# A change to a kernel

A Trainium2 kernel in raw Bass. Each change is traced through the code before it is run; then its result is given, and at the end why.

## The inputs

From the reference program:

~~~python
kernel_name = 'mk_gnn_preln_d4_gnn_r16_098c9e'
~~~

The reference program's inputs, by name, type and shape:

~~~text
x: float32 [3125, 256]
src: int32 [103125]
dst: int32 [103125]
edge_weight: float32 [103125]
L0_gnn_W1: float32 [256, 256]
L0_gnn_W2: float32 [256, 256]
L0_gnn_b: float32 [256]
L1_gnn_W: float32 [256, 256]
L1_gnn_b: float32 [256]
L1_gnn_W1: float32 [256, 256]
L1_gnn_b1: float32 [256]
L1_gnn_W2: float32 [256, 256]
L1_gnn_b2: float32 [256]
L2_gnn_W0: float32 [256, 256]
L2_gnn_b0: float32 [256]
L2_gnn_W1: float32 [256, 256]
L2_gnn_b1: float32 [256]
L2_gnn_gamma: float32 [256]
L2_gnn_beta: float32 [256]
L3_gnn_W: float32 [256, 256]
L3_gnn_attn_l: float32 [4, 64]
L3_gnn_attn_r: float32 [4, 64]
~~~

## The kernel

This version passes the check below. Parts that the changes do not touch are left out, as marked.

~~~python
import concourse.bass as bass
from concourse import mybir
import math
from contextlib import ExitStack
F32 = mybir.dt.float32
I32 = mybir.dt.int32
BF16 = mybir.dt.bfloat16
F32R = mybir.dt.float32r
ALU = mybir.AluOpType
ACT = mybir.ActivationFunctionType
AX = mybir.AxisListType
P = 128
N = 3125
D = 256
NT = -(-N // P)
NP = NT * P
E = 103125
EC = -(-E // P)
EP = EC * P
SH = 64
WS = 3 * SH
SB = 8
G = 26
NG = EC // G
GS = 8
# ... lines 26 to 34 stand in the diff
LONG = 8
CELLS = NP * NP
TAIL = 24
KF = EP + EC
MANY = 256
LN_EPS = 1e-5
H = 4
HD = D // H
FW = HD + 1
def skewed(eng, n, main, late=None, begun=False):
    late = late or (lambda k, s, r: None)
    if not begun:
        main(0, 0, 0)
    with eng.Fori(0, (n - 1) // 2) as i:
        main(2 * i + 1, 1, i)
        late(2 * i, 0, i)
        main(2 * i + 2, 0, i + 1)
        late(2 * i + 1, 1, i)
    if n % 2 == 0:
        main(n - 1, 1, n // 2 - 1)
        late(n - 2, 0, n // 2 - 1)
        late(n - 1, 1, n // 2 - 1)
    else:
        late(n - 1, 0, n // 2)
# ... lines 59 to 72 left out
class Chain:
    def __init__(self, eng, sem):
        self.eng, self.sem, self.n, self.rounds = eng, sem, 0, 0
    def do(self, ins):
        self.n += 1
        ins.then_inc(self.sem, 1)
    def after(self):
        self.eng.wait_ge(self.sem, self.rounds + self.n)
    def run(self, n, per, tile):
        start = self.n
        def counted(k, s, r):
            self.n, self.rounds = start, k * per
            tile(k, s, r)
            assert self.n - start == per, self.n - start
        skewed(self.eng, n, counted)
# ... lines 88 to 94 stand in the diff
        if name not in sems:
            sems[name] = ctx.enter_context(nc.semaphore(name))
        return sems[name]
# ... lines 98 to 104 stand in the diff
        counts_t = nc.dram_tensor("counts_t", [NT, P, NT, P], BF16)
        x1 = nc.dram_tensor("x_kept", [P, NT, D], F32)
        psum = ctx.enter_context(nc.psum_tensor("psum", [P, 8, 512], F32))
        xs = sb("xs", [P, NT, D])
        hx = sb("hx", [P, NT, D + 1])
        ident = sb("ident", [P, P])
# ... lines 111 to 117 left out
        shared = Shared()
        shared.most = sb("most", [P, 1])
# ... lines 120 to 123 left out
            ch.after()
        def aggregate_stats(ch):
            for t in range(NT):
                ch.do(ch.eng.bn_aggr(mv[:, t, :], stats[:, t, :]))
# ... lines 128 to 133 stand in the diff
        shared.counts, shared.counts_b, shared.counts_t, shared.x1 = counts, counts_b, counts_t, x1
        shared.psum, shared.xs = psum, xs
        shared.hx, shared.ident, shared.rso = hx, ident, rso
        shared.dinv, shared.rstd, shared.shift = dinv, rstd, shift
        shared.stats = stats
        shared.mv, shared.eps, shared.layernorm_stats = mv, eps, layernorm_stats
        shared.aggregate_stats, shared.sems = aggregate_stats, sems
        big = sb("big", [P, NT * H * FW])
        small = sb("small", [P, 4 * D])
        shared.big, shared.small = big, small
        shared.acc = big[:, 0:2 * NP].rearrange("p (o s) -> p o s", o=2)
        shared.wz = small[:, 0:2 * D].rearrange("p (c o) -> p c o", c=2)
        shared.wo = small[:, 2 * D:4 * D].rearrange("p (c o) -> p c o", c=2)
        shared.bz = sb("bz", [P, 2])
        phase_edges_and_l0(nc, sem, sb, shared)
        phase_l123(nc, sem, sb, shared, out)
def phase_edges_and_l0(nc, sem, sb, a):
    psum, xs, hx, ident, rso, dinv = a.psum, a.xs, a.hx, a.ident, a.rso, a.dinv
    rstd, shift, mv, eps = a.rstd, a.shift, a.mv, a.eps
    table, keyflat = a.table.ap(), a.keyflat.ap()
# ... lines 154 to 156 left out
    with ctx:
        def buf(name, shape, dt=F32):
            return sb(name, shape, dt, ctx)
        def pieces(flat, *shapes):
            at, got = 0, []
            for dt, *shape in shapes:
                n = -(-math.prod(shape) * (2 if dt == BF16 else 4) // 4)
                assert at + n <= flat.shape[-1], (at, n, flat.shape)
                t = flat[:, at:at + n]
                t = t if dt == F32 else t.bitcast(dt)
                names = "abcd"[:len(shape)]
                got.append(t.rearrange(f"p ({' '.join(names)}) -> p {' '.join(names)}", **dict(zip(names, shape))))
                at += n
            return got
        tk = buf("tk", [P, 2, NT, P, 2])
        zero = tk[:, 1, :, :, :].rearrange("p j d c -> p (j d c)")
# ... lines 173 to 176 left out
        wt = region[:, 2, :].rearrange("p (j s) -> p j s", j=NT)
        srci, ahead, key, fl, sent, red = pieces(
            region[:, :, :].rearrange("p a n -> p (a n)"), (I32, EC), (I32, 4 * EC),
# ... lines 180 to 190 stand in the diff
        ewt = buf("ewt", [P, EC])
        col = buf("l1col", [P, 10])
        bc = buf("bc", [P, 2, D])
        idxT = buf("idxT", [P, EC], I32)
        valT = buf("valT", [P, EC, 2])
        io = buf("io", [P, P])
        identb = buf("identb", [P, P], BF16)
        zbb = buf("zbb", [P, 512], BF16)
        st = buf("st", [P, 6])
        sti = buf("sti", [1, 1], I32)
        gmm = buf("gmm", [GR * NGS, 2])
        ends, endi = buf("ends", [1, 2, NGS]), buf("endi", [1, 2, NGS], I32)
# ... lines 203 to 215 left out
        away, flat = e1[:, :].rearrange("p (s e) -> p s e", s=2), sq[:, 0:P]
# ... lines 217 to 222 left out
        ranks = g1[0:1, 0:NGS]
        st1, mv1 = buf("st1", [P, 6]), buf("mv1", [P, 2])
        ln1 = buf("ln1", [P, 4])
# ... lines 226 to 239 stand in the diff
        block = ctx.enter_context(nc.Block())
# ... lines 241 to 255 stand in the diff
            eng.dma_start(wl1, a.w1[0:2 * D, :].rearrange("(c p) o -> p c o", p=P)).then_inc(sem("ld3"), 16)
            eng.dma_start(wo[:, :, :], a.w1[2 * D:3 * D, :].rearrange("(c p) o -> p c o", p=P)).then_inc(sem("ld3"), 16)
# ... lines 258 to 270 stand in the diff
            def load(k, s, r):
                eng.wait_ge(sem("tv"), 7 * k + 7)
                eng.sem_inc(sem("pass"), 1)
                eng.wait_ge(sem("ct"), k + 1)
                eng.sem_inc(sem("pass"), 1)
                eng.wait_ge(sem("wt"), k + 1)
                eng.sem_inc(sem("pass"), 1)
# ... lines 278 to 283 left out
                eng.sem_inc(sem("pass"), 1)
# ... lines 285 to 297 left out
        def _(eng):
            made = [0]
            def do(ins):
# ... lines 301 to 324 stand in the diff
                    eng.wait_ge(sem("cleared"), tiles)
                    eng.sem_inc(sem("pass"), 1)
# ... lines 327 to 333 stand in the diff
                        rests += 1
                    eng.indirect_dma_start(out=table, out_offset=bass.IndirectOffsetOnAxis(idxT[:, c:c + 1], 0),
                                           in_=valT[:, c, :], in_offset=None).then_inc(sem(f"scat{n % 2}"), 16)
                    if n and c == min(EC - 1, GS * g + (6 if n < NGS - 3 else 2)):
                        finish(n - 1)
            finish(NGS - 1)
        @block.vector
# ... lines 341 to 350 stand in the diff
            after()
            do(eng.tensor_reduce(st[:, 0:3], fl, AX.X, ALU.max))
            after()
            do(eng.tensor_tensor(st[:, 3:4], st[:, 0:1], st[:, 2:3], ALU.max))
            do(eng.tensor_scalar(st[:, 4:5], st[:, 1:2], float(LONG), None, ALU.mult))
            after()
            do(eng.scalar_tensor_tensor(out=st[:, 5:6], in0=st[:, 3:4], scalar=float(EP // SH + 1), in1=st[:, 4:5],
# ... lines 358 to 386 stand in the diff
                do(eng.tensor_copy(ends[:, :, :], endi[:, :, :]))
# ... lines 388 to 395 stand in the diff
                def equal(m, b):
                    out = eq[:, m % 2, :, :].rearrange("p f (j e) -> p f j e", j=SB)
                    eng.wait_ge(sem("we"), 8 * (c * blocks + b) + m + 1)
                    eng.wait_ge(sem("ef"), 8 * (c * blocks + b) + m + 1)
                    eng.tensor_tensor(out, kbp[:, s, :].unsqueeze(1).unsqueeze(1).to_broadcast([P, 2, SB, P]),
                                      overlap(win[:, s, :, SB * m:SB * m + P]), ALU.is_equal).then_inc(sem("eq"), 1)
                def weigh(m, b):
                    eng.wait_ge(sem("eq"), 8 * (c * blocks + b) + m + 1)
                    eng.wait_ge(sem("wf"), 8 * (c * blocks + b) + m + 1)
                    eng.tensor_tensor(many(wF[:, m % 2, :]), many(eq[:, m % 2, 0, :]),
                                      overlap(ewp[:, s, SB * m:SB * m + P]), ALU.mult).then_inc(sem("we"), 1)
                eng.wait_ge(sem(f"base{s}"), 32 * (c // 2) + 32)
                with eng.Fori(0, blocks) as b:
                    eng.wait_ge(sem(f"inp{s}"), (c // 2) * blocks + b + 1)
                    equal(0, b)
                    for m in range(1, SH // SB):
                        equal(m, b)
                        weigh(m - 1, b)
# ... lines 414 to 422 stand in the diff
                    do(eng.tensor_reduce(red[:, i, :], p.rearrange("p (j e) -> p e j", j=512 // P), AX.X, ALU.add))
                after()
                do(eng.scalar_tensor_tensor(out=red[:, 0, :], in0=red[:, 0, :], scalar=1.0, in1=away[:, s, :], op0=ALU.min, op1=ALU.mult))
                do(eng.tensor_tensor(red[:, 2, :], red[:, 2, :], ewb[:, s, :], ALU.add))
                after()
# ... lines 428 to 445 stand in the diff
            do(eng.tensor_copy(lob, t1))
            do(eng.tensor_copy(hib, t0))
            after()
            tile_k = io[0:1, 0:NT].unsqueeze(2).to_broadcast([1, NT, NGS])
# ... lines 450 to 473 left out
            eng.wait_ge(sem("io2"), 1)
            def onehot(g, s, r):
                cols = lambda t: t[:, bass.ds(G * g, G)].unsqueeze(1)
                if not (isinstance(g, int) and g == 0):
                    eng.wait_ge(sem("hfree"), g)
                eng.tensor_tensor(hlo[:, s, :, :], cols(lob).to_broadcast([P, P, G]), io2, ALU.is_equal).then_inc(sem("hot"), 1)
# ... lines 480 to 511 left out
            after()
            eng.sem_inc(sem("scaled"), 1)
            eng.wait_ge(sem("fold"), 1)
            do(eng.tensor_copy(wz[:, :, :].rearrange("p c o -> p (c o)"), pwz))
# ... lines 516 to 522 stand in the diff
            after()
            eng.sem_inc(sem("ab"), 2)
            eng.sem_inc(sem("af"), 3)
            ch2 = Chain(eng, sem("dve2"))
            begun = ch.n
            def step(cur, prev, last=False):
# ... lines 529 to 537 left out
                def itself(w):
                    eng.tensor_tensor(w, w, ident[:, :], ALU.add).then_inc(sem("diag"), 1)
# ... lines 540 to 574 left out
                if cur:
# ... lines 576 to 591 left out
                    eng.sem_inc(sem("pass"), 1)
                    do(eng.bn_stats(st1[:, :], row(xs, at)))
                    after()
                    eng.sem_inc(sem("pass"), 1)
# ... lines 596 to 609 left out
                    assert ch.n == begun + 13, ch.n - begun
                if last:
                    own()
            overlapped(eng, step)
# ... lines 614 to 620 stand in the diff
                eng.dma_start(d.rearrange("(p c) -> p c", p=w), sent[0:w, :]).then_inc(sem("flat"), 16)
            eng.wait_ge(sem("key"), 1)
            eng.dma_start(kf(keyflat[KF:KF + EP]), key).then_inc(sem("flat"), 16)
# ... lines 624 to 636 stand in the diff
                    eng.wait_ge(sem(f"free{s}"), (c // 2) * blocks + b + 1)
                    for to, t, off in ((win[:, s, 0, :], keyflat, SH * b + (KF + e + 1)),
                                       (win[:, s, 1, :], keyflat, (KF + e - SH) - SH * b),
                                       (ewin[:, s, :], a.ew, SH * b + (e + 1))):
                        eng.dma_start(to[:, 0:P + SH - 1], window(t, off)).then_inc(sem(f"win{s}"), 16)
                    eng.wait_ge(sem(f"base{s}"), 32 * (c // 2) + 32)
# ... lines 643 to 651 stand in the diff
            eng.activation(shift[:, :], mv[:, :, 1], ACT.Sqrt, bias=eps[:, :]).then_inc(sem("stat_r"), 1)
            eng.wait_ge(sem("stat_r"), 2)
            eng.activation(od2[:, 0, :], od2[:, 1, :], ACT.Sqrt).then_inc(sem("stat_r"), 1)
            eng.sem_inc(sem("ct"), 2)
            eng.sem_inc(sem("wt"), 2)
            eng.wait_ge(sem("scaled"), 1)
            for t in range(NT):
# ... lines 659 to 665 stand in the diff
                w = min(4, NT - 4 * g)
                eng.wait_ge(sem("tc"), 7 * k + g + 1)
                if g == 0 and not (isinstance(k, int) and k == 0):
# ... lines 669 to 671 left out
            def normal(k, to):
# ... lines 673 to 677 left out
                eng.sem_inc(sem("pass"), 1)
                eng.activation(to[:, :], xs[:, bass.ds(tile_at(k), 1), :].rearrange("p a d -> p (a d)"), ACT.Relu,
                               bias=ln1[:, 3:4], scale=ln1[:, 2:3]).then_inc(sem("g1"), 1)
            def step(cur, prev, last=False):
# ... lines 682 to 696 left out
                eng.sem_inc(sem("pass"), 1)
                eng.dma_start(counts[bass.ds(at, 1), :, :, :].rearrange("a p j d -> (a p) j d"), cs).then_inc(sem("cs_out"), 16)
# ... lines 699 to 705 left out
                eng.sem_inc(sem("pass"), 1)
                eng.dma_start(counts_t[:, :, bass.ds(at, 1), :].rearrange("j p k s -> p (j k) s"), ct).then_inc(sem("ct_out"), 16)
# ... lines 708 to 713 left out
                eng.sem_inc(sem("pass"), 1)
                eng.dma_start(counts_b[bass.ds(at, 1), :, :, :].rearrange("a p j d -> (a p) j d"), cb).then_inc(sem("cb_out"), 16)
# ... lines 716 to 723 left out
        @block.tensor
        def _(eng):
            mm = lambda o, l, r_, st, sp: eng.matmul(o, l, r_, start=st, stop=sp, skip_group_check=True)
# ... lines 727 to 733 stand in the diff
                def same(m, b):
                    eng.wait_ge(sem("eq"), 8 * (c * blocks + b) + m + 1)
                    for f, p in ((0, pF), (1, pB)):
                        for h in range(SB * P // 512):
                            last = mm(p, identb[:, :], eq[:, m % 2, f, 512 * h:512 * h + 512], False, False)
                    last.then_inc(sem("ef"), 1)
                def weights(m, b):
                    eng.wait_ge(sem("we"), 8 * (c * blocks + b) + m + 3)
                    for h in range(SB * P // 512):
                        last = mm(pW, ident[:, :], wF[:, m % 2, 512 * h:512 * h + 512], False, False)
                    last.then_inc(sem("wf"), 1)
                first = zeros(True, False)
                if c == 0:
                    first[1].then_inc(sem("ef"), 2)
                    first[2].then_inc(sem("wf"), 2)
                with eng.Fori(0, blocks) as b:
                    same(0, b)
                    for m in range(1, SH // SB):
                        same(m, b)
# ... lines 753 to 769 stand in the diff
                for c in range(G):
                    last = mm(ph, hlo[:, s, :, c], hhi[:, s, :, :, c].rearrange("p a n -> p (a n)"), False, False)
                last.then_inc(sem("hfree"), 1)
            skewed(eng, NG, degrees)
            mm(ph, identb[:, :], zbb[:, 0:4 * NT], False, True).then_inc(sem("deg"), 1)
            eng.wait_ge(sem("ld3"), 96)
            for m in range(2):
                for c in range(2):
                    mm(pwz[:, m * D:(m + 1) * D], wl1[:, c, m * P:(m + 1) * P], wl1[:, 2 + c, :], c == 0, c == 1)
            for m in range(2):
# ... lines 780 to 786 stand in the diff
                    o = (j - 4 * g) * P
                    last = eng.transpose(pC[:, g % 3, o:o + P], tk[:, s, j, :, 0], ident[:, :])
                last.then_inc(sem("tc"), 1)
# ... lines 790 to 844 left out
            eng.wait_ge(sem("cols"), QB)
# ... lines 846 to 849 left out
def phase_l12(nc, sem, sb, a, f):
    psum, xs, hx, ident = a.psum, a.xs, a.hx, a.ident
    flat2 = lambda t: t.rearrange("p a d -> p (a d)")
    with ExitStack() as ctx:
# ... lines 854 to 860 left out
        first = lambda g: min(4 * g, 3 * g + 4)
# ... lines 862 to 864 left out
        rows = lambda t: min(P, N - t * P)
# ... lines 866 to 890 left out
        w3, at, prod = buf("l3w", [P, 2, D + 2 * H]), buf("l3at", [P, 2, D]), buf("l3prod", [P, 2, D])
# ... lines 892 to 895 left out
        pT3, pF = psum[:, 4:6, 0:D], psum[:, 6:8, 0:D + 2 * H]
# ... lines 897 to 899 left out
        def _(eng):
            eng.dma_start(w[:, :, :], a.w2.rearrange("(c p) o -> p c o", p=P)).then_inc(s_("par"), 16)
            eng.dma_start(b1[:, :], a.vecs[3:4, :].to_broadcast([P, D])).then_inc(s_("par"), 16)
            eng.dma_start(col[:, :], a.cols).then_inc(s_("par"), 16)
            for n in range(NQ * JC):
# ... lines 905 to 912 left out
                if n == 2 * NB:
                    eng.wait_ge(m_("x"), (NT + 1) // 2)
                    eng.dma_start(a.x1.ap(), xs[:, :, :]).then_inc(s_("kept"), 16)
                if n == NB:
                    eng.dma_start(w3[:, :, 0:D], a.w3.rearrange("(c p) o -> p c o", p=P)).then_inc(s_("par3"), 16)
                    for i in range(2):
                        eng.dma_start(at[:, i, :], a.vecs[6 + i:7 + i, :].to_broadcast([P, D])).then_inc(s_("par3"), 16)
# ... lines 920 to 924 left out
        def _(eng):
            eng.wait_ge(s_("edge"), 1)
            eng.partition_all_reduce(f.edges[:, :], f.edge[:, :], P, bass.bass_isa.ReduceOp.max).then_inc(s_("edges"), 1)
        @block.scalar
        def _(eng):
# ... lines 930 to 935 left out
            def columns_of(n):
                for i, two in pairs_of(n):
                    eng.wait_ge(m_("T"), 2 * n + i + 1)
                    w = len(two) * P
                    eng.activation(acc[:, :, over(two)], pA[:, 0:2 * w].rearrange("p (c s) -> p c s", c=2), ACT.Copy).then_inc(m_("hT"), 1)
            def first_normal(n):
# ... lines 942 to 945 left out
                for t in tiles(n):
                    eng.activation(hx[:, t, 0:D], xs[:, t, :], ACT.Relu, bias=sh[:, t:t + 1], scale=rs[:, t:t + 1]).then_inc(m_("hx"), 1)
# ... lines 948 to 974 left out
            def feats(t):
                eng.wait_ge(s_("F"), t + 1)
                eng.activation(f.ftx[:, t, :, 0:HD], pF[:, t % 2, 0:D].rearrange("p (h d) -> p h d", h=H), ACT.Copy)
                eng.activation(f.sc[:, t, :], pF[:, t % 2, D:D + 2 * H], ACT.Copy).then_inc(s_("sc"), 1)
# ... lines 979 to 985 left out
            for g in range(NQ):
                eng.wait_ge(s_("ln"), g + 1)
                for i, t in enumerate(tiles(g)):
                    if t >= NH:
                        eng.wait_ge(s_("T3"), t - NH + 1)
                    eng.activation(h3[:, t % NH, :], xs[:, t, :], ACT.Relu, bias=sh[:, t:t + 1], scale=rs[:, t:t + 1]).then_inc(s_("h"), 1)
# ... lines 992 to 1002 left out
        def _(eng):
            mm = lambda o, l, r_, st, sp: eng.matmul(o, l, r_, start=st, stop=sp, skip_group_check=True)
# ... lines 1005 to 1061 left out
            for n in range(NQ * JC):
                g, j0 = n // JC, JC * (n % JC)
                cols = len(batch(g)) * P
# ... lines 1065 to 1283 left out
def l2_exact(nc, sem, sb, a, f):
    psum, xs, hx, ident = a.psum, a.xs, a.hx, a.ident
    flat2 = lambda t: t.rearrange("p a d -> p (a d)")
    with ExitStack() as ctx:
# ... lines 1288 to 1294 left out
        rows = lambda t: min(P, N - t * P)
# ... lines 1296 to 1306 left out
        w3, at, prod = buf("l3xw", [P, 2, D + 2 * H]), buf("l3xat", [P, 2, D]), buf("l3xprod", [P, 2, D])
# ... lines 1308 to 1312 left out
        pT3, pF = psum[:, 4:6, 0:D], psum[:, 6:8, 0:D + 2 * H]
# ... lines 1314 to 1380 left out
        def _(eng):
            mm = lambda o, l, r_, st, sp: eng.matmul(o, l, r_, start=st, stop=sp, skip_group_check=True)
# ... lines 1383 to 1402 left out
            for n in range(NQ * JC):
                g, j0 = n // JC, JC * (n % JC)
                cols = real(g)
# ... lines 1406 to 1578 left out
RANGES = [(0, 7), (7, 6), (13, 6), (19, 6), (19, 3), (22, 3)]
# ... lines 1580 to 1625 left out
    def sem(name):
        if name not in sems:
            sems[name] = ctx.enter_context(nc.semaphore(name))
        return sems[name]
    return sem
def cleared(nc, handles):
# ... lines 1632 to 1638 left out
    def sem(name):
        if name not in sems:
            sems[name] = left.pop()
        return sems[name]
    return sem
def l3_fast(nc, sem, sb, a, f, out):
    psum, xs, hx, ident = a.psum, a.xs, a.hx, a.ident
# ... lines 1646 to 1648 left out
    with ExitStack() as ctx:
# ... lines 1650 to 1667 left out
        pieces = lambda r: [(0, width(r))] if width(r) <= 512 else [(0, half(r)), (half(r), width(r))]
        span = lambda r: slice(RANGES[r][0], RANGES[r][0] + RANGES[r][1])
        ROWS_AT, TURN_AT, DIVIDE_AT, FINISH_AT, STORE_AT = 6, 3, 6, 10, 16
        WIDE_AT = (17, 20)
        block = ctx.enter_context(nc.Block())
        @block.sync
        def _(eng):
# ... lines 1675 to 1681 left out
            for p, (i, r) in enumerate(PASSES):
                t0, nt = RANGES[r]
                for k in range(NT):
# ... lines 1685 to 1694 left out
                    if p + 1 < len(PASSES) and k in WIDE_AT:
                        i2, r2 = PASSES[p + 1]
                        h, lo, n2 = 2 * i2 + WIDE_AT.index(k), RANGES[r2][0] * P, RANGES[r2][1] * P
# ... lines 1698 to 1853 left out
def l3_tail(nc, sem, sb, a, out):
    xs, o = a.xs, a.hx[:, :, 0:D]
    s_ = lambda n: sem("l3t_" + n)
    with ExitStack() as ctx:
# ... lines 1858 to 1881 left out
        def _(eng):
            full = lambda t0, t1: eng.dma_start(out[t0 * P:t1 * P, :].rearrange("(t p) d -> p t d", p=P), xs[:, t0:t1, :])
            for c, t in enumerate(parts):
                eng.wait_ge(s_("x"), c + 1)
                full(t.start, min(t.stop, NT - 1)).then_inc(s_("out"), 16)
            eng.dma_start(out[(NT - 1) * P:N, :], xs[0:N - (NT - 1) * P, NT - 1, :]).then_inc(s_("out"), 16)
            eng.wait_ge(s_("out"), 16 * (len(parts) + 1))
def l3_general(nc, sem, sb, a, ftx, sc, sc02, rr):
    psum, hx, ident = a.psum, a.hx, a.ident
    rows = nc.dram_tensor("rows", [2 * H, NP], F32)
# ... lines 1892 to 1894 left out
    with ExitStack() as ctx:
# ... lines 1896 to 1903 left out
        x1, x2, some = buf("x1", [P, NT, H]), buf("x2", [P, NT, H]), buf("some", [P, NT, H])
# ... lines 1905 to 1908 left out
        def _(eng):
            eng.wait_ge(s_("rtook"), 2 + 7)
            eng.dma_start(rows.ap(), rsb[:, :]).then_inc(s_("rows"), 16)
            eng.wait_ge(s_("rows"), 16)
            for h in range(H):
                eng.dma_start(a1[:, h, :], rows.ap()[h:h + 1, :].to_broadcast([P, NP])).then_inc(s_("a1"), 16)
# ... lines 1915 to 1924 left out
        def _(eng):
            eng.sem_inc(s_("mb"), 1)
            def mask(k, s, r):
                eng.wait_ge(s_(f"cm{s}"), 16 * r + 16)
                eng.wait_ge(s_("top"), k + 1)
                eng.sem_inc(s_("pass"), 1)
                eng.tensor_scalar(mb[:, s, :], cm[:, s, :, :].rearrange("p j s -> p (j s)"), 0.0, -BIG,
                                  ALU.is_equal, ALU.mult).then_inc(s_("mb"), 1)
            skewed(eng, NT, mask)
        @block.vector
        def _(eng):
# ... lines 1936 to 1938 left out
            def reduce(k, s, r):
# ... lines 1940 to 1942 left out
                eng.sem_inc(s_("pass"), 1)
                for h in range(H):
# ... lines 1945 to 1947 left out
                    eng.sem_inc(s_("pass"), 1)
                eng.tensor_copy(flat2(top[:, bass.ds(k, 1), :]), mx[:, s, :]).then_inc(s_("top"), 1)
# ... lines 1950 to 1973 left out
    with ExitStack() as ctx:
# ... lines 1975 to 1987 left out
        def _(eng):
            def head(h, u, i):
# ... lines 1990 to 1993 left out
                def load(cur, prev):
                    if cur:
                        k, s, half = cur
                        eng.wait_ge(s_("pm"), NT * h + k + (2 if isinstance(k, int) else 1))
# ... lines 1998 to 2002 left out
        def _(eng):
            def head(h, u, i):
                def step(cur, prev):
                    if cur:
                        k, s, half = cur
                        eng.wait_ge(s_(f"rb{u}"), 32 * i + 32)
                        eng.wait_ge(s_("mm"), NT * h + k + (4 if isinstance(k, int) else 1))
                        eng.activation(t4[:, s, :], rb[:, u, 0, :], ACT.Identity,
                                       bias=flat2(sc[:, bass.ds(k, 1), bass.ds(h, 1)])).then_inc(s_("t1"), 1)
# ... lines 2012 to 2018 left out
        def _(eng):
            eng.sem_inc(s_("ev"), 2)
            eng.sem_inc(s_("pm"), 2)
            def head(h, u, i):
# ... lines 2023 to 2038 left out
                eng.wait_ge(s_("mm"), NT * h + NT + 4)
# ... lines 2040 to 2055 left out
        def _(eng):
            eng.sem_inc(s_("mm"), 4)
            def head(h, u, i):
                def step(cur, prev):
                    if cur:
# ... lines 2061 to 2068 left out
                        last.then_inc(s_("mm"), 1)
                ring4(eng, step)
            heads(eng, head)
def kernel(**inp):
# ... lines 2073 to 2076 left out
    g = {k: np.asarray(v) for k, v in inp.items()}
    a = {}
    a["x"] = g["x"]
# ... lines 2080 to 2088 stand in the diff
                                                     "L2_gnn_beta")]).reshape(10, P).T.copy()
    a["w0"] = np.concatenate([g["L0_gnn_W1"], g["L0_gnn_W2"]])
    a["w1"] = np.concatenate([g["L1_gnn_W"].T, g["L1_gnn_W1"], g["L1_gnn_W2"]])
    a["w2"] = np.concatenate([g["L2_gnn_W0"].T, g["L2_gnn_W1"].T])
# ... lines 2093 to 2098 left out
~~~

## The check

Each version is built for the chip and then run in the instruction-level simulator with its race detector on. The run must end, and the outputs must be finite and agree with the reference within bounds. A version can fail by a data race, a semaphore race, a deadlock, NaN or inf, wrong values, a read of memory that it has not written, or a refusal by the build. The simulator fills memory that was never written with NaN and refuses most reads of bytes that still belong to an earlier tile.

## Change 1, to the kernel above

~~~diff
--- before.py
+++ after.py
@@ -26,9 +26,11 @@
 GR = 1
 NGS = -(-EC // GS)
 GROWS = -(-GR * NGS // 8) * 8
-QB = -(-EC // P)
-SPACING = [(0, 28, 1), (112, 224, 2), (336, 448, 4), (448, 560, 3), (672, EC, 2)]
-assert NG * G == EC and P % GS == 0 and SH % SB == 0
+S0 = EC % P
+QB = 1 + EC // P
+FWN = SH + S0 + SH
+FIRST_CODE, LATER_CODE = 28, 112
+assert NG * G == EC and P % GS == 0 and SH % SB == 0 and GR == 1
 ENDS, ENDS_AT = 3, 48
 ORDER = [*range(ENDS_AT), *range(NGS - ENDS, NGS), *range(ENDS_AT, NGS - ENDS)]
 TURNS = {NT - 3: NT - 1, NT - 2: NT - 3, NT - 1: NT - 2}
@@ -88,7 +90,7 @@
         self.n, self.rounds = start + n * per, 0
 class Shared:
     pass
-def build(nc, x_in, src, dst, ew, iota, spot, dstg, vecs, cols, w0, w1, w2, w3, out):
+def build(nc, x_in, src, dst, ew, first, firstw, iota, spot, dstg, vecs, cols, w0, w1, w2, w3, out):
     ctx = ExitStack()
     sems = {}
     def sem(name):
@@ -98,7 +100,7 @@
     with ctx:
         def sb(name, shape, dt=F32, c=ctx):
             return c.enter_context(nc.sbuf_tensor(name, shape, dt))
-        table = nc.dram_tensor("table", [CELLS + EP, 2], F32)
+        table = nc.dram_tensor("table", [CELLS + EP + P * P, 2], F32)
         keyflat = nc.dram_tensor("keyflat", [KF + 2 * EP + TAIL * EC], F32)
         counts = nc.dram_tensor("counts", [NT, P, NT, P], F32)
         counts_b = nc.dram_tensor("counts_b", [NT, P, NT, P], BF16)
@@ -128,6 +130,7 @@
             ch.after()
         shared.x_in, shared.src, shared.dst = x_in, src, dst
         shared.ew, shared.iota, shared.spot, shared.dstg = ew, iota, spot, dstg
+        shared.first, shared.firstw = first, firstw
         shared.vecs, shared.cols, shared.w0 = vecs, cols, w0
         shared.w1, shared.w2, shared.w3 = w1, w2, w3
         shared.table, shared.keyflat = table, keyflat
@@ -180,11 +183,13 @@
             (F32, EC), (F32, 3, EC), (F32, EC), (F32, 3, P))
         dsti, dst1, dst64, dst512 = (ahead[:, n:n + EC] for n in (0, 1, SH, LONG * SH))
         t0, t1, f0 = fl[:, 0, :].bitcast(I32), fl[:, 1, :].bitcast(I32), fl[:, 2, :]
-        eq, wF, win, ewin, kb, ewb = pieces(
+        eq, wF, win, ewin, kb, ewb, win_o, kb_o, away_o, red_o = pieces(
             acc[:, :, :].rearrange("p t d -> p (t d)"), (BF16, 2, 2, SB * P), (F32, 2, SB * P), (F32, 2, 2, WS),
-            (F32, 2, WS), (F32, 2, P), (F32, 2, P))
-        io2, hlo, lob, hib = pieces(hx[:, :, :].rearrange("p t d -> p (t d)"), (BF16, P, G), (BF16, 2, P, G),
-                                    (BF16, EC), (BF16, EC))
+            (F32, 2, WS), (F32, 2, P), (F32, 2, P), (F32, 2, S0 + SH - 1), (F32, S0), (F32, S0), (F32, 3, S0))
+        io2, hlo, lob, hib, first, firstw = pieces(
+            hx[:, :, :].rearrange("p t d -> p (t d)"), (BF16, P, G), (BF16, 2, P, G), (BF16, EC), (BF16, EC),
+            (I32, 2, FWN), (F32, S0 + S0 + SH - 1))
+        ewb_o, ewin_o = firstw[:, 0:S0], firstw[:, S0:S0 + S0 + SH - 1]
         wl1, hhi, wsp, dstg = pieces(tk[:, 0, :, :, :].rearrange("p j d c -> p (j d c)"), (F32, 4, D),
                                      (BF16, 2, 4, NT * G), (BF16, 3, EC), (I32, GS * P // GR))
         hhi = hhi.rearrange("p s a (n c) -> p s a n c", n=NT)
@@ -226,14 +231,15 @@
         pF, pB, pW = psum[:, 0, :], psum[:, 1, :], psum[:, 2, :]
         pt = psum[:, 3, 0:3 * P].rearrange("p (n e) -> p n e", n=3)
         kbp, ewp = psum[:, 4:6, 0:P], psum[:, 4:6, P:P + WS]
-        ph = psum[:, 6, 0:4 * NT]
+        ph_, ph = psum[:, 6, :], psum[:, 6, 0:4 * NT]
         pg = psum[:, 7, :]
         pq = psum[:, 0, 0:D + 1]
         pab, pe = psum[:, 1, :], psum[:, 1, 0:D]
         pC = psum[:, 2:5, :]
         pL = psum[:, 5:8, :]
         pwz, pbz = psum[:, 4, :], psum[:, 5, 0:2]
-        columns = lambda c: min(P, EC - c * P)
+        ends_at = lambda i: ph_[0:1, NGS * i:NGS * (i + 1)]
+        chunk_of = lambda c: 0 if c < S0 else 1 + (c - S0) // P
         def blocks_of(eng):
             eng.wait_ge(sem("shift"), 1)
             return eng.value_load(sti[0:1, 0:1], min_val=1, max_val=EP // SH + 1)
@@ -241,15 +247,22 @@
         @block.sync
         def _(eng):
             rows = lambda t: t.rearrange("(p c) -> p c", p=P)
-            eng.dma_start(srci, rows(a.src[0:EP])).then_inc(sem("ld"), 16)
             reach = bass.AP(tensor=a.dst.tensor, offset=a.dst.offset, ap=[[EC, P], [1, EC + LONG * SH]])
             eng.dma_start(ahead[:, 0:EC + LONG * SH], reach).then_inc(sem("ld"), 16)
+            eng.dma_start(dstg[0:GROWS, :], a.dstg).then_inc(sem("ldg"), 16)
+            eng.dma_start(srci, rows(a.src[0:EP])).then_inc(sem("lds"), 16)
             eng.dma_start(ewt[:, :], rows(a.ew[0:EP])).then_inc(sem("ldm"), 16)
-            eng.dma_start(dstg[0:GROWS, :], a.dstg).then_inc(sem("ldm"), 16)
             eng.dma_start(io[:, :], a.iota).then_inc(sem("ldm"), 16)
-            eng.dma_start(flat, a.spot).then_inc(sem("ldm"), 16)
+            tz = table[0:CELLS, :].rearrange("(k p c) w -> k p (c w)", k=NT, p=P)
+            def clear(k, s, r):
+                if s or not isinstance(k, int) or k:
+                    eng.wait_ge(sem(f"ztab{1 - s}"), 16 * (r + 1 if s else r))
+                    eng.sem_inc(sem("cleared"), 1)
+                eng.dma_start(tz[bass.ds(k, 1), :, :].rearrange("a p c -> (a p) c"), zero).then_inc(sem(f"ztab{s}"), 16)
+            eng.wait_ge(sem("zero"), 1)
+            clear(0, 0, 0)
+            clear(1, 1, 0)
             eng.wait_ge(sem("zero"), 2)
-            eng.wait_ge(sem("win0"), 48)
             eng.dma_start(xs[:, 0:NT - 1, :], a.x_in[0:(NT - 1) * P, :].rearrange("(t p) d -> p t d", p=P)).then_inc(sem("ldx"), 16)
             eng.dma_start(xs[0:N - (NT - 1) * P, NT - 1, :], a.x_in[(NT - 1) * P:N, :]).then_inc(sem("ldx"), 16)
             eng.dma_start(wl0[:, :, :], a.w0.rearrange("(c p) o -> p c o", p=P)).then_inc(sem("ld3"), 16)
@@ -258,13 +271,10 @@
             eng.dma_start(col[:, :], a.cols).then_inc(sem("ld3"), 16)
             for n in range(2):
                 eng.dma_start(bc[:, n, :], a.vecs[n:n + 1, :].to_broadcast([P, D])).then_inc(sem("ld3"), 16)
-            tz = table[0:CELLS, :].rearrange("(k p c) w -> k p (c w)", k=NT, p=P)
-            def clear(k, s, r):
-                if s or not isinstance(k, int):
-                    eng.wait_ge(sem(f"ztab{1 - s}"), 16 * (r + 1 if s else r))
-                    eng.sem_inc(sem("cleared"), 1)
-                eng.dma_start(tz[bass.ds(k, 1), :, :].rearrange("a p c -> (a p) c"), zero).then_inc(sem(f"ztab{s}"), 16)
-            skewed(eng, NT, clear)
+            with eng.Fori(0, (NT - 3) // 2) as i:
+                clear(2 * i + 2, 0, i + 1)
+                clear(2 * i + 3, 1, i + 1)
+            clear(NT - 1, 0, NT // 2)
             eng.wait_ge(sem("ztab0"), 16 * (NT - NT // 2))
             eng.sem_inc(sem("cleared"), 1)
             eng.wait_ge(sem("need"), 1)
@@ -301,24 +311,24 @@
                 made[0] += 1
                 ins.then_inc(sem("pool"), 1)
             do(eng.memset(sent, -1.0))
+            eng.memset(zero, 0.0).then_inc(sem("zero"), 1)
             do(eng.memset(ident[:, :], 0.0))
             do(eng.memset(zbb[:, :], 0.0))
             do(eng.memset(eps[:, :], LN_EPS))
             eng.wait_ge(sem("pool"), made[0])
-            eng.memset(zero, 0.0).then_inc(sem("zero"), 1)
-            eng.memset(xs[:, NT - 1, :], 0.0).then_inc(sem("zero"), 1)
             do(eng.affine_select(out=ident[:, :], in_=ident[:, :], compare_op=ALU.not_equal, fill=1.0,
                                  base=0, pattern=[[-1, P]], channel_multiplier=1))
             eng.wait_ge(sem("pool"), made[0])
             eng.tensor_copy(identb[:, :], ident[:, :]).then_inc(sem("const"), 1)
+            eng.memset(xs[:, NT - 1, :], 0.0).then_inc(sem("zero"), 1)
             def finish(n):
                 eng.wait_ge(sem(f"scat{n % 2}"), sum(16 * min(GS, EC - GS * h) for h in ORDER[n % 2:n + 1:2]))
                 eng.sem_inc(sem("done"), 1)
             late, rests = 20, 0
             chunks = 0
             for n, g in enumerate(ORDER):
-                if GS * g // P >= chunks:
-                    chunks = GS * g // P + 1
+                if chunk_of(min(EC, GS * g + GS) - 1) >= chunks:
+                    chunks = chunk_of(min(EC, GS * g + GS) - 1) + 1
                     eng.wait_ge(sem("cols"), chunks)
                 if g < late:
                     tiles = eng.value_load(clr[0:1, g:g + 1], min_val=1, max_val=NT)
@@ -327,7 +337,7 @@
                 elif g == late:
                     eng.wait_ge(sem("cleared"), NT)
                 for c in range(GS * g, min(EC, GS * g + GS)):
-                    if any(lo <= c < hi and c % every == every - 1 for lo, hi, every in SPACING):
+                    if c < FIRST_CODE or c >= LATER_CODE and c % 2:
                         if rests:
                             eng.wait_ge(sem("rest"), rests)
                         eng.memset(rest[:, :], 0.0).then_inc(sem("rest"), 1)
@@ -341,10 +351,14 @@
         def _(eng):
             ch = Chain(eng, sem("dve"))
             do, after = ch.do, ch.after
-            eng.wait_ge(sem("ld"), 32)
-            do(eng.scalar_tensor_tensor(out=key, in0=dsti, scalar=float(NP), in1=srci, op0=ALU.mult, op1=ALU.add))
-            after()
-            eng.sem_inc(sem("key"), 1)
+            eng.wait_ge(sem("win_o"), 48)
+            at_key = lambda out, lo, n: do(eng.scalar_tensor_tensor(out=out, in0=first[:, 1, lo:lo + n], scalar=float(NP),
+                                                                    in1=first[:, 0, lo:lo + n], op0=ALU.mult, op1=ALU.add))
+            at_key(win_o[:, 0, :], SH + 1, S0 + SH - 1)
+            at_key(win_o[:, 1, :], 0, S0 + SH - 1)
+            at_key(kb_o, SH, S0)
+            do(eng.scalar_tensor_tensor(out=away_o, in0=flat[:, 0:S0], scalar=float(CELLS + EP), in1=kb_o, op0=ALU.add, op1=ALU.subtract))
+            eng.wait_ge(sem("ld"), 16)
             do(eng.tensor_tensor(fl[:, 0, :], dsti, dst1, ALU.is_gt))
             do(eng.tensor_tensor(fl[:, 1, :], dsti, dst64, ALU.is_equal))
             do(eng.tensor_tensor(fl[:, 2, :], dsti, dst512, ALU.is_equal))
@@ -358,29 +372,29 @@
                                         op0=ALU.mult, op1=ALU.max))
             after()
             eng.sem_inc(sem("run"), 1)
+            eng.wait_ge(sem("lds"), 16)
+            do(eng.scalar_tensor_tensor(out=key, in0=dsti, scalar=float(NP), in1=srci, op0=ALU.mult, op1=ALU.add))
             eng.wait_ge(sem("run_t"), 1)
             do(eng.tensor_reduce(st[0:1, 0:1], pg[0:1, 0:P], AX.X, ALU.max))
             after()
+            eng.sem_inc(sem("key"), 1)
             do(eng.tensor_scalar(sti[:, :], st[0:1, 0:1], 1.0, None, ALU.max))
             after()
             eng.sem_inc(sem("shift"), 1)
             eng.sem_inc(sem("free0"), 1)
             eng.sem_inc(sem("free1"), 1)
             eng.sem_inc(sem("we"), 2)
+            eng.sem_inc(sem("we_o"), 2)
+            eng.wait_ge(sem("ldg"), 16)
+            do(eng.tensor_reduce(gmm[:, 0:1], dstg[0:NGS, :], AX.X, ALU.max))
+            do(eng.tensor_reduce(gmm[:, 1:2], dstg[0:NGS, :], AX.X, ALU.min))
+            after()
+            eng.sem_inc(sem("run"), 1)
             blocks = blocks_of(eng)
-            def extremes():
-                eng.wait_ge(sem("ldm"), 64)
-                do(eng.tensor_reduce(gmm[:, 0:1], dstg[0:GR * NGS, :], AX.X, ALU.max))
-                do(eng.tensor_reduce(gmm[:, 1:2], dstg[0:GR * NGS, :], AX.X, ALU.min))
-                after()
-                eng.sem_inc(sem("run"), 1)
             def reach():
                 eng.wait_ge(sem("run_t"), 2)
-                of4 = lambda i: pg[0:1, GR * NGS * i:GR * NGS * (i + 1)].rearrange("p (g r) -> p g r", r=GR)
-                do(eng.tensor_reduce(ends[:, 0, :], of4(0), AX.X, ALU.max))
-                do(eng.tensor_reduce(ends[:, 1, :], of4(1), AX.X, ALU.min))
-                after()
-                do(eng.tensor_copy(endi[:, :, :], ends[:, :, :]))
+                for i, op in ((0, ALU.max), (1, ALU.min)):
+                    do(eng.tensor_copy(endi[:, i, :], ends_at(i)))
                 after()
                 do(eng.tensor_scalar(endi[:, :, :], endi[:, :, :], 7, None, ALU.logical_shift_right))
                 after()
@@ -388,8 +402,47 @@
                 after()
                 do(eng.tensor_scalar(clr[:, :], ends[:, 0, :], 1.0, None, ALU.add))
                 after()
+            def opening():
+                some = SB * S0
+                by_shift = lambda t: t.rearrange("p (j e) -> p j e", j=SB)
+                def overlap(t):
+                    return bass.AP(tensor=t.tensor, offset=t.offset, ap=[*t.ap[:-1], [1, SB], t.ap[-1]])
+                def equal(m, b):
+                    eng.wait_ge(sem("we_o"), 8 * b + m + 1)
+                    eng.wait_ge(sem("ef_o"), 8 * b + m + 1)
+                    eng.tensor_tensor(eq[:, m % 2, :, 0:some].rearrange("p f (j e) -> p f j e", j=SB),
+                                      kb_o.unsqueeze(1).unsqueeze(1).to_broadcast([P, 2, SB, S0]),
+                                      overlap(win_o[:, :, SB * m:SB * m + S0]), ALU.is_equal).then_inc(sem("eq_o"), 1)
+                def weigh(m, b):
+                    eng.wait_ge(sem("eq_o"), 8 * b + m + 1)
+                    eng.wait_ge(sem("wf_o"), 8 * b + m + 1)
+                    eng.tensor_tensor(by_shift(wF[:, m % 2, 0:some]), by_shift(eq[:, m % 2, 0, 0:some]),
+                                      overlap(ewin_o[:, SB * m:SB * m + S0]), ALU.mult).then_inc(sem("we_o"), 1)
+                after()
+                with eng.Fori(0, blocks) as b:
+                    eng.wait_ge(sem("win_o"), 48 * b + 48)
+                    equal(0, b)
+                    for m in range(1, SH // SB):
+                        equal(m, b)
+                        weigh(m - 1, b)
+                    weigh(SH // SB - 1, b)
+                    eng.drain()
+                    eng.sem_inc(sem("free_o"), 1)
+                reach()
+                eng.wait_ge(sem("sums_o"), 1)
+                for i, p in enumerate((pB, pF, pW)):
+                    do(eng.tensor_reduce(red_o[:, i, :], p[:, 0:some].rearrange("p (j e) -> p e j", j=SB), AX.X, ALU.add))
+                after()
+                do(eng.scalar_tensor_tensor(out=red_o[:, 0, :], in0=red_o[:, 0, :], scalar=1.0, in1=away_o, op0=ALU.min, op1=ALU.mult))
+                do(eng.tensor_scalar(valT[:, 0:S0, 0], red_o[:, 1, :], 1.0, None, ALU.add))
+                do(eng.tensor_tensor(valT[:, 0:S0, 1], red_o[:, 2, :], ewb_o, ALU.add))
+                after()
+                do(eng.tensor_tensor(idxT[:, 0:S0], red_o[:, 0, :], kb_o, ALU.add))
+                after()
+                eng.sem_inc(sem("cols"), 1)
+                eng.wait_ge(sem("win_o"), 48 * blocks + 48)
             def dedupe(c):
-                s, n = c % 2, columns(c)
+                s = c % 2
                 many = lambda t: t.rearrange("p (j e) -> p j e", j=SB)
                 def overlap(t):
                     return bass.AP(tensor=t.tensor, offset=t.offset, ap=[*t.ap[:-1], [1, SB], t.ap[-1]])
@@ -414,9 +467,7 @@
                     weigh(SH // SB - 1, b)
                     eng.drain()
                     eng.sem_inc(sem(f"free{s}"), 1)
-                if c == 0:
-                    eng.wait_ge(sem("ldm"), 64)
-                do(eng.scalar_tensor_tensor(out=away[:, s, :], in0=flat, scalar=float(CELLS + c * P * P), in1=kb[:, s, :],
+                do(eng.scalar_tensor_tensor(out=away[:, s, :], in0=flat, scalar=float(CELLS + S0 * P + c * P * P), in1=kb[:, s, :],
                                             op0=ALU.add, op1=ALU.subtract))
                 eng.wait_ge(sem("sums"), c + 1)
                 for i, p in enumerate((pB, pF, pW)):
@@ -428,18 +479,16 @@
                 do(eng.tensor_tensor(red[:, 0, :], red[:, 0, :], kb[:, s, :], ALU.add))
                 after()
                 eng.sem_inc(sem("red"), 1)
-                if c == 0:
-                    reach()
                 eng.wait_ge(sem("turned"), c + 1)
-                to = slice(c * P, c * P + n)
-                do(eng.tensor_copy(idxT[:, to], pt[:, 0, 0:n]))
-                do(eng.tensor_scalar(valT[:, to, 0], pt[:, 1, 0:n], 1.0, None, ALU.add))
-                do(eng.tensor_copy(valT[:, to, 1], pt[:, 2, 0:n]))
+                to = slice(S0 + c * P, S0 + c * P + P)
+                do(eng.tensor_copy(idxT[:, to], pt[:, 0, :]))
+                do(eng.tensor_scalar(valT[:, to, 0], pt[:, 1, :], 1.0, None, ALU.add))
+                do(eng.tensor_copy(valT[:, to, 1], pt[:, 2, :]))
                 after()
                 eng.sem_inc(sem("cols"), 1)
-            extremes()
+            opening()
             dedupe(0)
-            dedupe(1)
+            eng.wait_ge(sem("ldm"), 32)
             do(eng.tensor_scalar(t0, srci, 7, None, ALU.logical_shift_right))
             do(eng.tensor_scalar(t1, srci, 127, None, ALU.bitwise_and))
             after()
@@ -516,7 +565,7 @@
             do(eng.tensor_tensor(bz[:, :], pbz, col[:, 2:4], ALU.add))
             after()
             eng.sem_inc(sem("tv"), 14)
-            for c in range(2, QB):
+            for c in range(1, QB - 1):
                 dedupe(c)
             do(eng.tensor_reduce(a.most[:, :], valT[:, :, 0], AX.X, ALU.max))
             do(eng.memset(acc[:, :, :], 0.0))
@@ -614,7 +663,10 @@
         @block.scalar
         def _(eng):
             kf = lambda t: t.rearrange("(p c) -> p c", p=P)
-            eng.wait_ge(sem("pool"), 4)
+            eng.dma_start(first, a.first).then_inc(sem("win_o"), 16)
+            eng.dma_start(firstw, a.firstw).then_inc(sem("win_o"), 16)
+            eng.dma_start(flat, a.spot).then_inc(sem("win_o"), 16)
+            eng.wait_ge(sem("pool"), 1)
             for d in (keyflat[0:EP], keyflat[KF + EP:KF + 2 * EP]):
                 eng.dma_start(kf(d), sent).then_inc(sem("flat"), 16)
             for d, w in ((keyflat[EP:KF], 1), (keyflat[KF + 2 * EP:KF + 2 * EP + TAIL * EC], TAIL)):
@@ -624,13 +676,13 @@
             eng.wait_ge(sem("flat"), 80)
             blocks = blocks_of(eng)
             def windows(c):
-                s, e = c % 2, c * P * P
+                s, e = c % 2, S0 * P + c * P * P
                 cut = lambda t, off: t[off:off + P * P].rearrange("(p e) -> p e", e=P)
                 def window(t, off):
                     base = t[bass.ds(off, P)]
                     return bass.AP(tensor=base.tensor, offset=base.offset, ap=[[P, P], [1, P + SH - 1]])
                 if c > 1:
-                    eng.wait_ge(sem("cols"), c - 1)
+                    eng.wait_ge(sem("cols"), c)
                 eng.dma_start(kb[:, s, :], cut(keyflat, KF + e)).then_inc(sem(f"base{s}"), 16)
                 eng.dma_start(ewb[:, s, :], cut(a.ew, e)).then_inc(sem(f"base{s}"), 16)
                 with eng.Fori(0, blocks) as b:
@@ -643,9 +695,17 @@
                     eng.activation(kbp[:, s, :], kb[:, s, :], ACT.Copy)
                     eng.wait_ge(sem(f"win{s}"), 48 * ((c // 2) * blocks + b) + 48)
                     eng.activation(ewp[:, s, 0:P + SH - 1], ewin[:, s, 0:P + SH - 1], ACT.Copy).then_inc(sem(f"inp{s}"), 1)
+            def following(to, t, off):
+                base = t[bass.ds(off, P)]
+                reach = bass.AP(tensor=base.tensor, offset=base.offset, ap=[[S0, P], [1, S0 + SH - 1]])
+                eng.dma_start(to, reach).then_inc(sem("win_o"), 16)
+            with eng.Fori(0, blocks) as b:
+                eng.wait_ge(sem("free_o"), b + 1)
+                following(win_o[:, 0, :], keyflat, SH * b + (KF + SH + 1))
+                following(win_o[:, 1, :], keyflat, (KF - SH - SH) - SH * b)
+                following(ewin_o, a.ew, SH * b + (SH + 1))
             windows(0)
-            windows(1)
-            eng.wait_ge(sem("ldm"), 64)
+            eng.wait_ge(sem("ldm"), 32)
             eng.activation(io2, io[:, :].unsqueeze(2).to_broadcast([P, P, G]), ACT.Copy).then_inc(sem("io2"), 1)
             eng.wait_ge(sem("stat"), 1)
             eng.activation(od3[:, 0, :], od2[:, 0, :], ACT.Sqrt).then_inc(sem("stat_r"), 1)
@@ -659,7 +719,7 @@
                 eng.activation(hx[:, t, 0:D], xs[:, t, :], ACT.Relu, bias=od3[:, 1, t:t + 1], scale=od3[:, 0, t:t + 1])\
                    .then_inc(sem("u"), 1)
             eng.wait_ge(sem("tv"), 14)
-            for c in range(2, QB):
+            for c in range(1, QB - 1):
                 windows(c)
             eng.sem_inc(sem("abfree"), 1)
             def take(k, g):
@@ -727,7 +787,34 @@
             eng.wait_ge(sem("const"), 1)
             eng.wait_ge(sem("run"), 1)
             eng.transpose(pg[0:1, 0:P], st[:, 5:6], ident[:, :]).then_inc(sem("run_t"), 1)
+            eng.wait_ge(sem("run"), 2)
+            for i in range(2):
+                last = eng.transpose(ends_at(i), gmm[:, i:i + 1], ident[0:NGS, 0:NGS])
+            last.then_inc(sem("run_t"), 1)
             blocks = blocks_of(eng)
+            def opening():
+                some = SB * S0
+                def zeros(st, sp):
+                    return [mm(t, identb[:, :], zbb[:, :], st, sp) for t in (pF, pB, pW)]
+                def same(m, b):
+                    eng.wait_ge(sem("eq_o"), 8 * b + m + 1)
+                    for f, p in ((0, pF), (1, pB)):
+                        last = mm(p[:, 0:some], identb[:, :], eq[:, m % 2, f, 0:some], False, False)
+                    last.then_inc(sem("ef_o"), 1)
+                def weights(m, b):
+                    eng.wait_ge(sem("we_o"), 8 * b + m + 3)
+                    mm(pW[:, 0:some], ident[:, :], wF[:, m % 2, 0:some], False, False).then_inc(sem("wf_o"), 1)
+                begun = zeros(True, False)
+                begun[1].then_inc(sem("ef_o"), 2)
+                begun[2].then_inc(sem("wf_o"), 2)
+                with eng.Fori(0, blocks) as b:
+                    same(0, b)
+                    for m in range(1, SH // SB):
+                        same(m, b)
+                        weights(m - 1, b)
+                    weights(SH // SB - 1, b)
+                zeros(False, True)[2].then_inc(sem("sums_o"), 1)
+                eng.wait_ge(sem("cols"), 1)
             def dedupe(c):
                 def zeros(st, sp):
                     return [mm(t, identb[:, :], zbb[:, :], st, sp) for t in (pF, pB, pW)]
@@ -753,17 +840,12 @@
                         weights(m - 1, b)
                     weights(SH // SB - 1, b)
                 zeros(False, True)[2].then_inc(sem("sums"), 1)
-                if c == 0:
-                    eng.wait_ge(sem("run"), 2)
-                    for i in range(2):
-                        last = eng.transpose(pg[0:1, GR * NGS * i:GR * NGS * (i + 1)], gmm[:, i:i + 1], ident[0:GR * NGS, 0:GR * NGS])
-                    last.then_inc(sem("run_t"), 1)
                 eng.wait_ge(sem("red"), c + 1)
                 for i in range(3):
                     last = eng.transpose(pt[:, i, :], red[:, i, :], ident[:, :])
                 last.then_inc(sem("turned"), 1)
+            opening()
             dedupe(0)
-            dedupe(1)
             mm(ph, identb[:, :], zbb[:, 0:4 * NT], True, False).then_inc(sem("hfree"), 1)
             def degrees(g, s, r):
                 eng.wait_ge(sem("hot"), 4 * g + 4)
@@ -780,7 +862,7 @@
                 for c in range(2):
                     last = mm(pbz[:, m:m + 1], wl1[:, 2 + c, m * P:(m + 1) * P], col[:, c:c + 1], c == 0, c == 1)
             last.then_inc(sem("fold"), 1)
-            for c in range(2, QB):
+            for c in range(1, QB - 1):
                 dedupe(c)
             def turn(k, s, g):
                 for j in range(4 * g, min(NT, 4 * g + 4)):
@@ -2080,9 +2162,14 @@
     a["src"] = np.concatenate([g["src"], np.full(EP - E, NP - 1, np.int32)])
     a["dst"] = np.concatenate([g["dst"], np.full(EP - E, NP - 1, np.int32), NP + np.arange(EC, dtype=np.int32)])
     a["ew"] = np.concatenate([g["edge_weight"], np.zeros(EP - E + EP + TAIL * EC, np.float32)])
+    ahead = [np.concatenate([np.full(SH, pad, np.int32), a[n]]) for n, pad in (("src", 0), ("dst", -1))]
+    a["first"] = np.stack([np.stack([t[S0 * p:S0 * p + FWN] for t in ahead]) for p in range(P)])
+    a["firstw"] = np.stack([np.concatenate([a["ew"][S0 * p:S0 * p + S0], a["ew"][S0 * p + 1:S0 * p + S0 + SH]]) for p in range(P)])
     a["iota"] = np.tile(np.arange(P, dtype=np.float32), (P, 1))
     a["spot"] = np.arange(P * P, dtype=np.float32).reshape(P, P)
-    a["dstg"] = np.concatenate([g["dst"], np.full(GROWS * GS * P // GR - E, NP - 1, np.int32)]).reshape(GROWS, GS * P // GR)
+    by_col = np.concatenate([a["dst"][0:S0 * P].reshape(P, S0).T, a["dst"][S0 * P:EP].reshape(EC - S0, P),
+                             np.full((GROWS * GS - EC, P), NP - 1, np.int32)])
+    a["dstg"] = by_col.reshape(GROWS, GS * P)
     a["vecs"] = np.stack([g["L0_gnn_b"], g["L1_gnn_b2"], g["L2_gnn_b0"], g["L2_gnn_b1"], g["L2_gnn_gamma"],
                           g["L2_gnn_beta"], g["L3_gnn_attn_l"].reshape(D), g["L3_gnn_attn_r"].reshape(D)])
     a["cols"] = np.stack([g[n].reshape(2, P) for n in ("L1_gnn_b", "L1_gnn_b1", "L2_gnn_b0", "L2_gnn_gamma",
~~~

### Trace

1. Hunks in order.
- Constants: S0, QB, FWN and FIRST_CODE/LATER_CODE replace SPACING. `EC = 806`, so `S0 = 38`, `QB = 7`, `FWN = 166`, `NGS = 101`, `GROWS = 104`.
- `build`: two new inputs, a longer `table`, two new `Shared` fields.
- `pieces`: `win_o, kb_o, away_o, red_o` in `acc`; `first, firstw` in `hx`.
- PSUM names: `ph_` (bank 6), `ends_at`, `chunk_of`.
- sync: loads split over `ld`, `lds`, `ldg`, `ldm`; the first two table clears move forward.
- gpsimd: order of memsets, `chunk_of`, spacing of the `rest` memsets.
- vector: `at_key`, `away_o`, moved `key`, the `gmm` reduction, `opening()`, `dedupe` over six full chunks.
- scalar: three early DMAs on `win_o`, `following`, shifted `windows`.
- tensor: early transposes to bank 6, `opening()`, `dedupe` renumbered.
- host: `first`, `firstw`, regrouped `dstg`.

2. Space. `hx` has 25*257 = 6425 words. The pieces take 1664 + 3328 + 403 + 403 + 332 + 139 = 6269. `acc` has 6400 words; the pieces take 2048 + 2048 + 768 + 384 + 256 + 256 + 202 + 38 + 38 + 114 = 6152. Both asserts in `pieces` hold.

3. Inputs. The dictionary order x, src, dst, ew, first, firstw, iota, spot matches the new signature of `build`. `first[p, n, i]` is element 38p + i - 64. For p = 127 the slice ends at 4826 + 166 = 4992, inside the array. The padding gives key -1*3200 + 0, which no real key equals.

4. Window indices. `at_key(win_o[:, 0, :], SH + 1, ...)` takes i = 65..165, flat offsets +1..+101. `at_key(win_o[:, 1, :], 0, ...)` takes offsets -64..+36. `following` at b = 0 uses KF + 65 and KF - 128, which are the windows for the second block. The greatest overlapped index is 56 + 7 + 37 = 100, inside 101 columns. The shifts agree.

5. Spill addresses. `away_o` uses CELLS + 103168 + 128p + e, whose largest value is the last of `CELLS + EP + P * P` rows. Later chunks start at CELLS + 4864 and six of 16384 end at CELLS + 103168. The ranges are disjoint, and 10359552 is below 2^24, so fp32 holds it exactly.

6. The vector opening, in order:
`eng.wait_ge(sem("win_o"), 48)`, three `at_key` calls, the last `at_key(kb_o, SH, S0)`, then `do(eng.scalar_tensor_tensor(out=away_o, in0=flat[:, 0:S0], ..., in1=kb_o, ...))`.
Is the wait on 48 enough for the inputs? Three DMAs each add 16 and no fourth is issued until `free_o`, so 48 means that `first`, `firstw` and `flat` have all landed. That closes the inputs.

7. Does anything order the write of `kb_o` before its read into `away_o`? `at_key` is a bare `do(...)`, and `do` only counts and attaches `then_inc(self.sem, 1)`. The wait is `after()`, and no `after()` stands between the two instructions. The next wait, `eng.wait_ge(sem("ld"), 16)`, comes after the read and concerns another semaphore. At this point `dve` has been raised for by three instructions, and the fourth starts with no wait for 3.
The two are on the same queue. The Trainium skill, VectorE page, says that the DRAIN does not make a same-engine read-after-write safe: measured, the tail of a tile just written is read stale unless a semaphore or an intervening operation stands between. Here no vector operation stands between, and all 38 columns are freshly written. The read of `kb_o` is therefore unordered with its write. This is a data race on SBUF.

8. Could another piece of code supply the order? The neighbouring dependent pairs in this kernel all have an explicit wait: `tensor_reduce(st[:, 0:3]...)` then `after()` then the read of `st[:, 0:1]`; `red` updates then `after()`; on gpsimd the `ident` memset is followed by `wait_ge(sem("pool"), made[0])` before `affine_select`. The `after()` inside the later `opening()` comes too late for `away_o`, although it does cover `win_o` and `kb_o` for `equal`. The suspicion stands.

9. Does a deadlock come earlier? `equal` for m = 0, 1 in b = 0 waits `ef_o` 1 and 2, given by `begun[1].then_inc(sem("ef_o"), 2)`. m = 2 waits 3, given by `same(0)`. `weights(m)` waits `we_o` m + 3: 2 seeded, m + 1 from `weigh`. At m = 7 it is 10, and 2 + 8 are available. For b = 1, m = 0 the wait is `we_o` 9 in `equal`, met after `weigh(6)`. `win_o` reaches 48 + 48 after the first `following`, whose `free_o` comes from the drained loop. The chain moves.

10. `run` 2 needs `ldg`, a DMA issued early on sync. `run_t` 2 comes from the tensor queue before `opening`, and `reach()` reads it afterwards. Bank 6 is next written by `mm(ph, ...)`, after `eng.wait_ge(sem("cols"), 1)`, which follows `reach()`. No conflict between the engines there.

11. Clears: tiles 0 and 1, then i = 0..10 give 2..23, then 24. The last waits for `ztab1` 16*12 = 192, which the twelve odd tiles supply. `zero` at 1 comes from the memset of `zero` and at 2 from that of `xs`, issued later after a `pool` wait. `windows(2)` waits `cols` 2, supplied by the opening and `dedupe(0)`, so `kb[:, 0, :]` is free. These close.

12. Operand legality: `first` is int32 read beside fp32 output, as `dsti` and `srci` are; `ends_at` is a one-partition fp32 row of 101 columns in bank 6, copied by the vector engine to int32 in SBUF. Nothing here calls for a build refusal.

13. Weighing. Indices, space, counts and the long handshakes hold. The single fault is the read of `kb_o` by the `away_o` instruction directly behind its writer with no `after()`. It lies at the start of the vector stream, before any scatter or output, and is present on every schedule. A stale read would also put wrong spill addresses in `away_o`, but the unordered access is met first. The forecast is a data race.

Verdict before the run: it fails with a data race (chance of passing: 7 in 100).

### Result

The version failed with a data race.

~~~text
RaceCondition: Single-core race (core 0)
READ(big) without proper synchronization with prior op WRITE(big) which is DVE instruction #3, but this READ is only synchronized with DVE instructions through #0.
Prior Instruction I-3909 : DVE TensorScalarPtr out=[dt.float32@big_set+5962:[[6500, 128], [1, 38]]] in=[dt.int32@hx_set+6028:[[6425, 128], [1, 38]], 3200, dt.int32@hx_set+5862:[[6425, 128], [1, 38]]] op0=AluOpType.mult reverse0=False op1=AluOpType.add reverse1=False apply_transpose=False is_tensor_scalar_addr=False is_scalar_tensor_tensor=True is_tensor_tensor_scan=False negate_second_output=False  update:S[dve]++1
Current Instruction I-3910 : DVE TensorScalarPtr out=[dt.float32@big_set+6000:[[6500, 128], [1, 38]]] in=[dt.float32@sq_set:[[256, 128], [1, 38]], 10343168, dt.float32@big_set+5962:[[6500, 128], [1, 38]]] op0=AluOpType.add reverse0=False op1=AluOpType.subtract reverse1=False apply_transpose=False is_tensor_scalar_addr=False is_scalar_tensor_tensor=True is_tensor_tensor_scan=False negate_second_output=False  update:S[dve]++1
~~~

## Trying a fix

Step 7 already found this. The message's prior I-3909 is `at_key(kb_o, SH, S0)`, DVE #3, writing `big` at 5962; the current I-3910 reads those 38 columns for `away_o`, synchronized only through #0. A wait for `dve` at 3 must stand between them.

~~~diff
--- before.py
+++ after.py
@@ -358,4 +358,5 @@
             at_key(win_o[:, 1, :], 0, S0 + SH - 1)
             at_key(kb_o, SH, S0)
+            after()
             do(eng.scalar_tensor_tensor(out=away_o, in0=flat[:, 0:S0], scalar=float(CELLS + EP), in1=kb_o, op0=ALU.add, op1=ALU.subtract))
             eng.wait_ge(sem("ld"), 16)
~~~

The added `after()` waits for `dve` at 3, the count of the three `at_key` calls, so `kb_o` has landed before it is read. It adds no increment, so every later count stands, and it waits only on instructions already issued. Space is unchanged. The remaining risk is a second fault that the early race hid, perhaps in left-out lines or in the scalar queue's lowered wait on `pool`; the printed handshakes balance. Chance of passing: 88 in 100.

The patched version passed the check.

The patched version passed, so the wait that the new `after()` adds closes the pair, and no further fault appeared in the simulator; it was not run on a chip. The patch cures the fault. Every line of the change stays. The worry about `pool` and left-out lines was a guess, which the pass did not bear out.

## Why change 1 failed

The Trainium skill's VectorE page gives the rule: the DRAIN does not make a same-engine read-after-write safe, and the tail of a tile just written was measured stale.

Before the change, `away` read `kb`, which a DMA had filled, after a wait on `base{s}`. The change computes `kb_o` on the vector engine, and that wait has no counterpart there. A chip is exposed too: stale `kb_o` would give wrong spill indices.

The trace in hindsight. The forecast was right, for the right cause. Step 7 decided it, and step 8 ruled out another cover.

Step 1 is false in listing `chunk_of` under "PSUM names": it maps a column to its chunk.

Step 5 is false in "whose largest value is the last of `CELLS + EP + P * P` rows". `away_o` reads `flat[:, 0:S0]`, so the largest offset past CELLS + EP is 127*128 + 37 = 16293; the last row is at 16383. The bound still holds.

Step 9 is false in "`win_o` reaches 48 + 48 after the first `following`". One call adds 16; the three calls of one loop trip are needed.

The failing run stopped at this pair and said nothing about the later handshakes. The patched version ran through them and passed.

To carry over. When a change adds dependent instructions on the vector engine, check that a wait that covers the write's completion, or an explicit drain, stands between each write and its read; a wait for the input DMAs does not order them.
